# A change to a kernel

A Trainium2 kernel in Tile. Each change is traced through the code before it is run; then its result is given, and at the end why.

## The inputs

From the reference program:

~~~python
kernel_name = 'mk_adj_resnorm_d4_adj_512_239d31'
~~~

The reference program's inputs, by name, type and shape:

~~~text
x: float32 [3327, 512]
adj: int32 [3327, 3327]
L0_gnn_W: float32 [8, 512, 64]
L0_gnn_a1: float32 [8, 64]
L0_gnn_a2: float32 [8, 64]
L1_gnn_W_self: float32 [512, 512]
L1_gnn_b_self: float32 [512]
L1_gnn_W_nb: float32 [512, 512]
L1_gnn_b_nb: float32 [512]
L1_gnn_W_comb: float32 [1024, 512]
L1_gnn_b_comb: float32 [512]
L2_gnn_W_nb: float32 [512, 512]
L2_gnn_b_nb: float32 [512]
L2_gnn_W_line: float32 [512, 512]
L2_gnn_b_line: float32 [512]
L3_gnn_W: float32 [4, 128, 128]
L3_gnn_a: float32 [4, 256]
~~~

## The kernel

This version passes the check below. Parts that the changes do not touch are left out, as marked.

~~~python
from contextlib import ExitStack
import concourse.bass as bass
import concourse.tile as tile
from concourse import mybir
from concourse.masks import make_identity
from concourse._compat import with_exitstack
F32 = mybir.dt.float32
BF16 = mybir.dt.bfloat16
FP8 = mybir.dt.float8e4
F32R = mybir.dt.float32r
I32 = mybir.dt.int32
I8 = mybir.dt.int8
# ... lines 13 to 17 left out
AX = mybir.AxisListType
PSUM = bass.MemoryType.PSUM
DRAM = bass.MemoryType.DRAM
P = 128
BIG = 1e30
EPS = 1e-5
GAT_ALPHA = 0.2
# ... lines 25 to 48 left out
):
    nc = tc.nc
    N, D = x.shape
    NB = (N + P - 1) // P
    NP = NB * P
    LAST = N - (NB - 1) * P
    DC = D // P
    def row(src, n, rows=P):
        return bass.AP(tensor=src.tensor, offset=src.offset, ap=[[0, rows], [1, n]])
    const = ctx.enter_context(tc.tile_pool(name="const", bufs=1))
    dram = ctx.enter_context(tc.tile_pool(name="dram", bufs=1, space=DRAM))
    ident = const.tile([P, P], F32, name="ident")
# ... lines 61 to 67 left out
    ones = const.tile([P, 1], F32, name="ones")
# ... lines 69 to 76 left out
    deg = const.tile([P, NB], F32, name="deg")
# ... lines 78 to 107 left out
        mv = fin.tile([P, 2], F32, name="mv")
        nc.vector.bn_aggr(mv, st)
        rs = fin.tile([P, 1], F32, name="rs")
# ... lines 111 to 120 left out
        for c0 in range(0, n, P):
# ... lines 122 to 129 left out
        M = OUT + 1 if FUSED else OUT
        HM = H * M
        with ExitStack() as lay:
            keep = lay.enter_context(tc.tile_pool(name=lname + "keep", bufs=1))
# ... lines 134 to 144 left out
            with tc.tile_pool(name=lname + "pw", bufs=1) as wp, \
# ... lines 146 to 157 left out
                    pt = ps.tile([P, DC, P], F32, name="pt")
                    for c in range(DC):
                        nc.tensor.transpose(pt[:, c, :], xb[:, c * P:(c + 1) * P], ident)
                    xt = xp.tile([P, DC, P], F32, name="xt")
                    nc.scalar.copy(xt, pt)
                    pw = ps.tile([P, H, OUT], F32, name="pw")
                    pf = ps.tile([P, 2 * H], F32, name="pf")
# ... lines 165 to 218 left out
                    tc.tile_pool(name=lname + "sp", bufs=2, space=PSUM) as ps:
# ... lines 220 to 252 left out
                ps = pm.enter_context(tc.tile_pool(name=lname + "mp", bufs=2, space=PSUM))
# ... lines 254 to 267 left out
                        acc = ps.tile([P, 2, 512], F32, name="acc")
# ... lines 269 to 304 left out
                            pt = ps.tile([P, G, M], F32, name="pt", tag="tr")
# ... lines 306 to 323 left out
    def aggregate(lname, src, dst, edge, rrow, load_weights, dense):
        with ExitStack() as lay:
            one = lay.enter_context(tc.tile_pool(name=lname + "1", bufs=1))
            two = lay.enter_context(tc.tile_pool(name=lname + "2", bufs=2))
            three = lay.enter_context(tc.tile_pool(name=lname + "3", bufs=3))
            fin = lay.enter_context(tc.tile_pool(name=lname + "f", bufs=2))
            pa = lay.enter_context(tc.tile_pool(name=lname + "pa", bufs=1, space=PSUM))
            ps = lay.enter_context(tc.tile_pool(name=lname + "ps", bufs=2, space=PSUM))
# ... lines 332 to 335 left out
            for b0, nb in chunks(4):
                W = nb * P
# ... lines 338 to 341 left out
                acc = pa.tile([P, DC, 512], F32, name="acc")
# ... lines 343 to 349 left out
                at = two.tile([P, DC, 4 * P], F32, name="at")
                for c in range(DC):
                    nc.vector.tensor_mul(at[:, c, :W], acc[:, c, :W], rr[:, :W])
                xt = two.tile([P, DC, 4 * P], F32, name="xt")
                for c in range(DC):
                    pt = ps.tile([P, 512], F32, name="pt")
# ... lines 356 to 360 left out
        wt = one.tile([P, DC, D], F32, name=name)
# ... lines 362 to 364 left out
            pt = ps.tile([P, 512], F32, name="pt")
# ... lines 366 to 369 left out
    def l0_weights(wp, xp):
        H, _, OUT = l0_w.shape
# ... lines 372 to 375 left out
        for s, src in enumerate((l0_a1, l0_a2)):
# ... lines 377 to 384 left out
        wn = one.tile([P, DC, D], F32, name="wn")
# ... lines 386 to 388 left out
        bc = one.tile([P, D], F32, name="bc")
# ... lines 390 to 395 left out
    def l1_dense(one, fin, ps, weights, b0, nb, at, xt, xr, dst):
        ws, wn, wc, bc, bs = weights
        W = nb * P
# ... lines 399 to 401 left out
                pt = ps.tile([P, 512], F32, name="pt")
# ... lines 403 to 407 left out
            po = ps.tile([P, D], F32, name="po")
# ... lines 409 to 419 left out
        wn = transposed_weight(one, two, ps, l2_w_nb, "wn")
# ... lines 421 to 427 left out
        wn, wl, bn, bl = weights
# ... lines 429 to 431 left out
                po = ps.tile([P, D], F32, name="po")
# ... lines 433 to 444 left out
    def l3_weights(wp, xp):
        H, K, OUT = l3_w.shape
# ... lines 447 to 453 left out
        table = (((raw, r), (raw, i), (raw, j), (raw, k)),
# ... lines 455 to 466 left out
    gat("l3", xs_d[2], out, l3_w.shape[0], l3_w.shape[2], l3_weights, False)
HEAVY = ((0, 9, 1760, 120, 9, 3), (9, 18, 1792, 120, 9, 3), (18, 27, 1792, 120, 9, 3))
CAPS = (0, 2368, 1856, 1568, 1376, 1280, 1152, 1088, 1024, 992, 928, 896, 864, 832, 800, 768, 768, 736, 704,
        704, 672, 672, 672, 640, 640, 608)
SLOTS = (0, 48, 40, 40, 32, 32, 32, 32, 32) + (24,) * 17
# ... lines 472 to 485 stand in the diff
        self.cuts, self.room, self.K, self.rounds, self.at = cuts, room, K, rounds, at
        L = self.L = -(-room // P)
        self.idx = pool.tile([P, L], U32, name=f"idx{name}")
        self.dst = pool.tile([P, L], BF16, name=f"dst{name}")
        self.nmid = pool.tile([P, 1], F32, name=f"nmid{name}")
    def places(self, c):
        return min(P, self.room - c * P)
class Banks:
    def __init__(self, rest, **pools):
        self.rest, self.pools, self.shared = rest, pools, {}
    def tile(self, *args, **kw):
        tag = kw.pop("tag", kw["name"])
        tag = self.shared.get(tag, tag)
        return self.pools.get(tag, self.rest).tile(*args, tag=tag, **kw)
class Ring:
    def __init__(self, width, *tiles):
        self.parts = [t[:, :t.shape[1] // width * width].rearrange("p (n w) -> p n w", w=width) for t in tiles]
        self.part, self.at, self.live = 0, 0, []
    def ahead(self):
        left = self.parts[self.part].shape[1] - self.at
        return left if left > 1 else self.parts[(self.part + 1) % len(self.parts)].shape[1]
    def take(self, g):
        while self.at + g > self.parts[self.part].shape[1]:
            self.part, self.at = (self.part + 1) % len(self.parts), 0
        part, at = self.part, self.at
        self.at += g
        assert all(part != q or at + g <= a or a + n <= at for q, a, n in self.live)
        self.live.append((part, at, g))
        return self.parts[part][:, at:at + g, :]
    def done(self):
        self.live.pop(0)
class Stages:
    def __init__(self):
        self.live = []
    def add(self, stages):
        self.live.append(stages)
    def step(self):
        for stages in list(self.live):
            if next(stages, self) is self:
                self.live.remove(stages)
    def drain(self, between=lambda: None):
        while self.live:
            self.step()
            between()
@with_exitstack
def sparse_path(ctx, tc, flag_i, x, adj, l0_w, l0_a1, l0_a2, l1_w_self, l1_b_self, l1_w_nb, l1_b_nb,
                l1_w_comb, l1_b_comb, l2_w_nb, l2_b_nb, l2_w_line, l2_b_line, l3_w, l3_a, out):
    nc = tc.nc
    N, D = x.shape
    NB = (N + P - 1) // P
    NP = NB * P
    LAST = N - (NB - 1) * P
    DC = D // P
    HW = NP // 2
    assert LAST == P - 1 and NB % 2 == 0
    def row(src, n, rows=P):
        return bass.AP(tensor=src.tensor, offset=src.offset, ap=[[0, rows], [1, n]])
    def pool_in(lay, name, bufs=1, **kw):
        return lay.enter_context(tc.tile_pool(name=name, bufs=bufs, reuse_waits="tile", **kw))
    const = pool_in(ctx, "s_const")
    dram = ctx.enter_context(tc.tile_pool(name="s_dram", bufs=1, space=DRAM))
    keep = pool_in(ctx, "s_keep")
# ... lines 548 to 550 left out
        parts = HEAVY if b == 0 else ((0, SEGMENTS[b], CAPS[b], SLOTS[b], SEGMENTS[b], 1),)
        total = parts[-1][1]
        lists.append([])
        for q, (s0, s1, room, K, n, rounds) in enumerate(parts):
# ... lines 555 to 557 left out
    NL = sum(map(len, lists))
# ... lines 559 to 566 left out
    deg = keep.tile([P, NB], F32, name="deg")
# ... lines 568 to 570 left out
    def iota(name, n, dtype, step, base, mult, pool=const):
# ... lines 572 to 575 left out
    ident = const.tile([P, P], F32, name="s_ident")
# ... lines 577 to 579 left out
    ones = const.tile([P, P], F32, name="s_ones")
# ... lines 581 to 583 left out
    slot = iota("slot", KMAX, I16, 1, 0, 0)
# ... lines 585 to 591 left out
    before = const.tile([P, P], BF16, name="before")
# ... lines 593 to 596 left out
    step = const.tile([P, P], F32, name="step")
# ... lines 598 to 606 left out
    nc.gpsimd.memset(point5, 0.5)
    H0, _, OUT0 = l0_w.shape
    H3, _, OUT3 = l3_w.shape
    ROWS = N + 2
# ... lines 611 to 617 stand in the diff
    def store(dst_d, b, t, shift=0):
        for p0, p1 in rows_of(b):
            nc.sync.dma_start(dst_d[shift + b * P + p0:shift + b * P + p1, :], t[p0:p1])
    def load(t, src_d, b):
        if b == NB - 1:
            nc.gpsimd.memset(t[96:P, :], 0.0)
        for p0, p1 in rows_of(b):
            nc.sync.dma_start(t[p0:p1], src_d[b * P + p0:b * P + p1, :])
    def transposed(pool, ps, src, xsum=None, b=0):
        pt = ps.tile([P, DC, P], F32, name="pt", tag="tr")
        for c in range(DC):
            nc.tensor.transpose(pt[:, c, :], src[:, c * P:(c + 1) * P], ident)
        xt = pool.tile([P, DC, P], F32, name="xt")
# ... lines 631 to 639 left out
    def times(ps, xt, w):
        po = ps.tile([P, D], F32, name="po")
        for c in range(DC):
            nc.tensor.matmul(po, xt[:, c, :], w[:, c], start=c == 0, stop=c == DC - 1)
        return po
# ... lines 645 to 647 left out
        mv = fin.tile([P, 2], F32, name="mv")
# ... lines 649 to 651 left out
        for _ in range(AHEAD):
            yield
        rs = fin.tile([P, 1], F32, name="rs")
# ... lines 655 to 667 left out
        nc.scalar.activation(r0, r0, AF.Exp, scale=-0.5)
        yield
        return newton(fin, mv, r0)
    def newton(fin, mv, r0):
        rs = fin.tile([P, 1], F32, name="rs")
        nc.vector.scalar_tensor_tensor(rs, mv[:, 1:2], EPS, r0, ALU.add, ALU.mult)
        nc.vector.scalar_tensor_tensor(rs, rs, -0.5, r0, ALU.mult, ALU.mult)
        nc.vector.scalar_tensor_tensor(rs, rs, 1.5, r0, ALU.add, ALU.mult)
        return rs
    def pieces(t3, t, src=None):
        src = t if src is None else src
        nc.scalar.copy(t3[:, 0], src)
        yield
        nc.vector.tensor_sub(t, src, t3[:, 0])
        yield
# ... lines 683 to 692 stand in the diff
        nm = fin.tile([P, 1], F32, name="nm")
        nc.vector.scalar_tensor_tensor(nm, mv[:, 0:1], -1.0, rs, ALU.mult, ALU.mult)
        nc.scalar.activation(o, y, AF.Identity, bias=nm, scale=rs)
    def structure(big, mid, ps, m0):
# ... lines 697 to 708 left out
        def masks(b, ab):
# ... lines 710 to 717 left out
        for k, b in enumerate(order):
# ... lines 719 to 725 left out
                lone = mid.tile([P, 1], F32, name="lone")
                nc.vector.tensor_scalar(lone, deg[:, b:b + 1], 0.0, None, ALU.is_equal)
            for q, l in enumerate(lists[b]):
# ... lines 729 to 754 left out
                some = mid.tile([P, K], F32, name="some")
# ... lines 756 to 779 left out
                W = K + 2
# ... lines 781 to 806 left out
    def groups(ring, blocks=range(NB)):
# ... lines 808 to 827 left out
    def kept(sall, b, at, g):
        return None if sall is None or b == 0 else sall[:, first[b] + at:first[b] + at + g, :]
    def select(pool, which, c0, g, dtype=F32, s=None):
        kw = {} if s is None else dict(saturate=False)
        s = pool.tile([P, GROUP, P], dtype, name="sel") if s is None else s
        nc.vector.tensor_tensor(s[:, :g, :], lane1[:, None, :].to_broadcast([P, g, P]),
                                which[:, c0:c0 + g, None].to_broadcast([P, g, P]), ALU.is_equal, **kw)
        return s
    class Gat:
        def __init__(self, name, table, H, OUT, w, k):
            self.table, self.H, self.OUT, self.w, self.k = table, H, OUT, w, k
            self.M = OUT + 2
# ... lines 840 to 846 stand in the diff
                pw.append(ps.tile([P, self.w.shape[3]], F32, name="po"))
                for c in range(DC):
                    nc.tensor.matmul(pw[s], xt[:, c, :], self.w[:, c, s, :], start=c == 0, stop=c == DC - 1)
            return pw
# ... lines 851 to 857 stand in the diff
                nc.scalar.copy(self.fall[:, :2 * H, b].rearrange("p (k t h) -> p k t h", k=2, t=2)[:, :, s, :],
                               by_head[:, :, 0:OUT + 2:OUT + 1].rearrange("p h k -> p k h"))
            store(self.table, b, tb.rearrange("p h m -> p (h m)"), 2)
        def finish(self, pool, ps):
            H, OUT = self.H, self.OUT
            mean = pool.tile([1, H, self.M], F32, name="mean")
            xs = pool.tile([P, DC], F32, name="xs")
            nc.vector.tensor_reduce(xs, self.xsum, AX.X, ALU.add)
            pmean = ps.tile([1, D], F32, name="pmean", tag="po")
# ... lines 867 to 872 left out
            mx = pool.tile([P, n], F32, name="mx")
            f1, f2 = self.fall[:, :H, :], self.fall[:, H:2 * H, :]
# ... lines 875 to 880 left out
            pt = ps.tile([P, DC, P], F32, name="ptm", tag="tr")
            nc.tensor.transpose(pt[:n, 0, :], mx, ident)
            mc = pool.tile([n, 1], F32, name="mc")
            nc.vector.tensor_reduce(mc, pt[:n, 0, :], AX.X, ALU.max)
            dg = pool.tile([n, n], F32, name="dgm")
            nc.vector.tensor_scalar(dg, ident[:n, :n], mc, None, ALU.mult)
            pb = ps.tile([P, 512], F32, name="pb", tag="tr")
            nc.tensor.matmul(pb[:, :n], ones[:n, :], dg, start=True, stop=True)
            bc = pool.tile([P, n], F32, name="bc")
            nc.vector.tensor_copy(bc, pb[:, :n])
            nc.vector.tensor_copy(mean[:, :, OUT], bc[0:1, :H])
            nc.vector.tensor_scalar(mean[:, :, OUT + 1], bc[0:1, :H], GAT_ALPHA, None, ALU.mult)
# ... lines 893 to 899 stand in the diff
            u = self.fall[:, H:2 * H, :]
            v = self.fall[:, 2 * H:, :]
            nc.vector.tensor_sub(u, f1, sh)
            nc.vector.scalar_tensor_tensor(v, f1, GAT_ALPHA, sh, ALU.mult, ALU.subtract)
            for _ in pieces(self.own, self.fall[:, H:, :]):
                pass
            sp = pool.tile([P, H], F32, name="sp")
            nc.vector.tensor_add(sp, bc[:, :H], bc[:, H:2 * H])
            mxs = mx[:, 0:1]
            nc.vector.tensor_reduce(mxs, sp, AX.X, ALU.max)
# ... lines 910 to 980 stand in the diff
            H, OUT, M = self.H, self.OUT, self.M
            hh = H // 2
            G = gather(ring, self.table, l, c0, g)
            m = l.places(c0 + g - 1)
            for p0 in range(m, P, 32):
                nc.scalar.copy(G[p0:p0 + 32, g - 1].rearrange("p (h m) -> p h m", m=M)[:, :, OUT:],
                               zeros[p0:p0 + 32, :2 * H].rearrange("p (h s) -> p h s", s=2))
            far = sp.tile([P, GROUP * P], I16, name="far")
            nc.scalar.activation(far[:, :g * P], place[:, c0 * P:(c0 + g) * P], AF.Abs, bias=l.nmid, scale=2.0)
            yield
            have = kept(sall, b, at, g)
# ... lines 992 to 994 left out
            pg = pone.tile([P, 512], F32, name="pg")
# ... lines 996 to 1001 left out
            S = sp.tile([P, GROUP, P], F32, name="sel")
# ... lines 1003 to 1022 left out
            if at == 0:
                accs[b] = [pacc.tile([P, hh, M], F32, name="acc") for s in range(2)]
            for c in range(g):
                m = l.places(c0 + c)
                for s in range(2):
                    nc.tensor.matmul(accs[b][s], S[:m, c, :], G[:m, c, s * hh * M:(s + 1) * hh * M],
                                     start=at + c == 0, stop=at + c == chunks_of[b] - 1)
            ring.done()
            if at + g == chunks_of[b]:
                done(b, accs.pop(b))
        def summed(self, fin, acc, xb):
# ... lines 1034 to 1040 stand in the diff
            for s in range(2):
                for k in range(hh):
                    nc.scalar.activation(h[:, s, k], acc[s][:, k, :OUT], AF.Identity, scale=rden[:, s, k])
            hq = h.rearrange("p s h o -> p (s h o)")
            e = fin.tile([P, D], F32, name="e")
            nc.scalar.activation(e, hq, AF.Exp)
            yield
            nc.vector.scalar_tensor_tensor(hq, hq, 0.0, xb, ALU.max, ALU.add)
            nc.vector.scalar_tensor_tensor(e, e, 1.0, hq, ALU.min, ALU.add)
            mv = moments(fin, e)
            rs = yield from (rstd if self.k == 0 else power)(fin, mv)
            return e, mv, rs
    def by_heads(w, c, H):
        return w[:, c].rearrange("p s (h m) -> p s h m", h=H // 2)[:, :, :, 1:1 + D // H]
    def score_weights(w, tmp, a, H, OUT):
        hh = H // 2
# ... lines 1057 to 1065 left out
    row0 = wpool.tile([P, NB, P], FP8, name="row0")
    near0 = wpool.tile([P, NB, P], FP8, name="near0")
    xres = [wpool.tile([P, D], F32, name=f"xres{b}") for b in range(NB)]
    lay, listlay, wxlay = ExitStack(), ExitStack(), ExitStack()
    room = pool_in(ctx, "s_rows")
    rows = room.tile([P, RING], F32, name="gt", tag="ring")
    big = pool_in(listlay, "l0big")
    def lent(n, dtype=F32):
        nonlocal free
        at, free = free, free + n * mybir.dt.size(dtype) // 4
        return rows[:, at:free].bitcast(dtype)
    free = 0
# ... lines 1078 to 1080 left out
    wn = pool_in(lay, "l1wn", side="right").tile([P, DC, D], F32, name="wn1")
    work = Stages()
    with ExitStack() as pro:
# ... lines 1084 to 1088 left out
        ps = Banks(ps1, po=ps3, tr=ps2)
# ... lines 1090 to 1098 left out
        for s, src in enumerate((l0_a1, l0_a2)):
# ... lines 1100 to 1111 left out
        def fused_weights():
            wc = lent(2 * DC * D).rearrange("p (c o) -> p c o", o=D)
            nc.sync.dma_start(wc, l1_w_comb.rearrange("(c p) o -> p c o", p=P))
            bc = wp.tile([P, D], F32, name="bcomb")
# ... lines 1116 to 1120 left out
            for s, (src, o) in enumerate(((l1_w_self, wx), (l1_w_nb, wn))):
                for i in range(DC):
# ... lines 1123 to 1127 left out
                    po = times(ps, rt, wc[:, s * DC:(s + 1) * DC, :])
                    nc.scalar.copy(o[:, i, :], po)
            pb = ps.tile([P, D], F32, name="po")
            for k in range(2 * DC):
                bb = wp.tile([P, P], F32, name="bb", bufs=2)
                nc.vector.tensor_copy(bb, bs[:, k].to_broadcast([P, P]))
# ... lines 1134 to 1145 stand in the diff
            nc.vector.tensor_tensor_scan(so_far, m0, m0, 0.0, ALU.add, ALU.bypass)
            for o in (row0, near0):
                if o is near0:
                    nc.vector.scalar_tensor_tensor(near, so_far, KEEP, m0, ALU.is_le, ALU.mult)
                for c0 in range(0, NB, 8):
                    g = min(8, NB - c0)
                    yield
                    pt = banks.tile([P, 8, P], BF16, name="lp")
                    for c in range(g):
                        src = m0 if o is row0 else near
# ... lines 1156 to 1179 left out
    pools = (Ring(H0 * (OUT0 + 2), rows), pool_in(lay, "l0s", 2, side="right"),
             pool_in(lay, "l0pa", 4, space=PSUM), pool_in(lay, "l0p2", 2, space=PSUM))
    fin = pool_in(lay, "l0f", side="right")
    ps = pool_in(lay, "l0p1", 1, space=PSUM)
    banks.rest, banks.pools, banks.shared = ps, {}, dict(lp="tr", pv="po")
    accs, xin = {}, {}
    def layer0(b, acc):
        work.add(layer0_end(b, acc))
    def layer0_end(b, acc):
        yield
        x1 = xres[b]
        e, mv, rs = yield from g0.summed(fin, acc, x1)
        scaled_by_act(x1, e, fin, mv, rs)
# ... lines 1193 to 1200 stand in the diff
        yield
        zb = fin.tile([P, D], F32, name="tb")
        nc.scalar.copy(zb, times(ps, xt, wx))
        store(z1_d, b, zb)
    wn2 = None
    def transposed_weights():
        for src, o in ((l2_w_nb, wn2), (l2_w_line, wl2)):
            for k in range(DC):
# ... lines 1209 to 1212 left out
                pt = ps.tile([P, DC, P], F32, name="pt", tag="tr")
                for c in range(DC):
                    nc.tensor.transpose(pt[:, c, :], raw[:, c * P:(c + 1) * P], ident)
                nc.scalar.copy(o[:, :, k * P:(k + 1) * P], pt)
    w2lay = ExitStack()
    for k, item in enumerate(groups(pools[0], order)):
        while ready < order.index(item[0]):
            more()
        work.add(g0.group(item, pools, accs, layer0))
        work.step()
        more(2 if k % 8 == 0 else 1)
# ... lines 1224 to 1230 stand in the diff
            work.add(transposed_weights())
    work.drain()
    lay.close()
    ctx.enter_context(tc.manual_schedule())
    nc.vector.tensor_add(deg, half[:, 0, :], half[:, 1, :])
    nc.vector.tensor_scalar(rdeg, deg, 1.0, None, ALU.max)
# ... lines 1237 to 1240 left out
        for c0 in range(0, NB, GROUP):
            yield 0, None, c0, min(GROUP, NB - c0), c0
    def mixed():
        left, ahead = list(range(1, NB)), 0
        mean = sum(chunks_of[1:]) / len(left)
# ... lines 1246 to 1249 left out
    def mean_group(item, table, whole0, done, sall=None):
        b, l, c0, g, at = item
        n = NB if b == 0 else chunks_of[b]
        if b == 0:
            G = ring.take(g)
            for c in range(g):
                m = LAST if c0 + c == NB - 1 else P
                r0 = 2 + (c0 + c) * P
                nc.gpsimd.dma_start(G[:m, c, :], table[r0:r0 + m, :])
            yield
            S = sp.tile([P, GROUP, P], F32R, name="selr")
            nc.scalar.activation(S[:, :g], whole0[:, c0:c0 + g, :], AF.Identity)
# ... lines 1262 to 1284 stand in the diff
    ends = Stages()
    def both():
        work.step()
        ends.step()
    ring = Ring(2 * D, room.tile([P, RING], F32R, name="gm", tag="ring").bitcast(F32),
                aside.tile([P, MORE], F32R, name="gn", tag="aside").bitcast(F32))
    mlay = ExitStack()
    pacc = pool_in(mlay, "l1pa", 2, space=PSUM)
    left0 = [0]
    with ExitStack() as lay:
        fin = pool_in(lay, "l1f", 2)
        wp = pool_in(lay, "l2b")
        bn = wp.tile([P, D], F32, name="bn")
# ... lines 1298 to 1313 stand in the diff
            zb = xin.pop(b)
            y = fin.tile([P, D], F32, name="e")
            nc.vector.scalar_tensor_tensor(y, acc, rdeg[:, b:b + 1], zb, ALU.mult, ALU.add)
            nc.vector.tensor_add(y, y, bias1)
            nc.vector.scalar_tensor_tensor(y, y, 0.0, xres[b], ALU.max, ALU.add)
            mv = moments(fin, y)
            rs = yield from root(fin, mv)
            x2 = xres[b]
            scaled(x2, y, mv, rs)
            yield
            xt = transposed(xts, ps, x2)
            yield
            po = times(ps, xt, wn2)
# ... lines 1327 to 1345 stand in the diff
                nc.scalar.mul(y, acc0, rnear)
                yield
                nc.vector.scalar_tensor_tensor(y, y, SAGE_ALPHA, y, ALU.mult, ALU.max)
                nc.vector.tensor_add(xres[0], y, xres[0])
        def own_part(b, xt=None):
            yield
            if xt is None:
                xt = transposed(xts, ps, xres[b])
                yield
            po = times(ps, xt, wl2)
            yield
            xi = fin.tile([P, D], F32, name="xi")
            nc.vector.tensor_add(xi, po, bl)
            nc.vector.scalar_tensor_tensor(xi, xi, SAGE_ALPHA, xi, ALU.mult, ALU.max)
            nc.vector.tensor_add(xres[b], xi, xres[b])
        for items in (first_items(), groups(ring, range(1, NB))):
            for item in items:
                b, at = item[0], item[4]
# ... lines 1364 to 1370 stand in the diff
                both()
        while late or work.live or ends.live:
            if late and not work.live:
                ends.add(own_part(late.pop(0)))
# ... lines 1375 to 1385 stand in the diff
        def score_parts():
            Q = OUT3 // 4
            raw3 = wp.tile([P, H3, 4, Q], F32, name="raw3", tag="pr")
            nc.sync.dma_start(raw3.rearrange("p h s q -> p h (s q)"), l3_w.rearrange("h p o -> p h o"))
            a3 = wp.tile([P, 2, H3, OUT3], F32, name="a3")
            for s in range(2):
                nc.sync.dma_start(a3[:, s], bass.AP(tensor=l3_a.tensor, offset=l3_a.offset + s * OUT3,
                                                    ap=[[0, P], [2 * OUT3, H3], [1, OUT3]]))
            yield
            yield
            for c, parts in enumerate(((0, 1, 2, 3), (-1, 0, 3, -2), (-2, -3, 0, 1), (-3, 2, -1, 0))):
                yield
                for s, part in enumerate(parts):
                    o = by_heads(w3, c, H3)[:, :, :, s * Q:(s + 1) * Q]
                    src = raw3[:, :, abs(part), :].rearrange("p (s h) q -> p s h q", s=2)
# ... lines 1401 to 1408 left out
        def layer2_end(b, acc):
            yield
            y = xres[0]
            if b:
                y = fin.tile([P, D], F32, name="e")
                nc.scalar.mul(y, acc, rdeg[:, b:b + 1])
                yield
                nc.vector.scalar_tensor_tensor(y, y, SAGE_ALPHA, y, ALU.mult, ALU.max)
                nc.vector.tensor_add(y, y, xres[b])
            mv = moments(fin, y)
            rs = yield from root(fin, mv)
            scaled(xres[b], y, mv, rs)
# ... lines 1421 to 1429 stand in the diff
            if left0 and weights not in ends.live:
                ends.add(layer2_end(left0.pop(), None))
        while work.live or ends.live:
            both()
        assert not left0
        rows = room.tile([P, RING], F32, name="gr", tag="ring")
        extra = aside.tile([P, MORE], F32, name="gx", tag="aside")
# ... lines 1437 to 1445 stand in the diff
            ends.add(layer3_end(b, acc))
        def layer3_end(b, acc):
            yield
            e, mv, rs = yield from g3.summed(fin, acc, xres[b])
            o = fin.tile([P, D], F32, name="o")
            scaled_by_act(o, e, fin, mv, rs)
            store(out, b, o)
        def verdict():
# ... lines 1454 to 1462 left out
            room = fin.tile([P, NL], F32, name="room")
# ... lines 1464 to 1467 left out
            nc.vector.tensor_tensor(bad[:, 1, :], bad[:, 1, :], room, ALU.is_gt)
            tot = fin.tile([P, 2], F32, name="tot")
            nc.vector.tensor_reduce(tot[:, 0:1], bad, AX.XY, ALU.add)
            nc.vector.tensor_reduce(tot[:, 1:2], spread, AX.X, ALU.add)
            nc.vector.tensor_add(tot[:, 0:1], tot[:, 0:1], tot[:, 1:2])
            yield
            pt = pools[3].tile([P, 512], F32, name="pg")
# ... lines 1475 to 1496 stand in the diff
@with_exitstack
def kernel_body(ctx: ExitStack, tc: tile.TileContext, *args):
    nc = tc.nc
    pool = ctx.enter_context(tc.tile_pool(name="flagp", bufs=1))
# ... lines 1501 to 1509 left out
def kernel(**inputs):
# ... lines 1511 to 1517 left out
    for name in _INS:
        a = _np.ascontiguousarray(inputs[name])
        arrays[f"in_{name}_dram"] = a
        args.append(nc.dram_tensor(f"in_{name}_dram", a.shape, _mybir.dt.from_np(a.dtype), kind="ExternalInput").ap())
    for i, (shape, dtype) in enumerate(_OUTS):
        dt = _mybir.dt.from_np(_np.dtype(dtype))
        args.append(nc.dram_tensor(f"out_{i}_dram", shape, dt, kind="ExternalOutput").ap())
# ... lines 1525 to 1529 left out
~~~

## The check

Each version is built for the chip and then run in the instruction-level simulator with its race detector on. The run must end, and the outputs must be finite and agree with the reference within bounds. A version can fail by a data race, a semaphore race, a deadlock, NaN or inf, wrong values, a read of memory that it has not written, or a refusal by the build. The simulator fills memory that was never written with NaN and refuses most reads of bytes that still belong to an earlier tile. Tile gives a tile its slot at its first write; tiles of one tag take their slots in the order in which the code first writes them, while other ready work may be reordered; a deadlock over slots is found when the kernel is built.

## Change 1, to the kernel above

~~~diff
--- before.py
+++ after.py
@@ -472,14 +472,13 @@
 SEGMENTS = (0, 16, 12, 10, 9, 8, 8, 8, 7, 7, 7, 7, 7, 6, 6, 6, 6, 6, 6, 6, 6, 6, 6, 6, 6, 6)
 GROUP = 4
 SPAN = 10
-LATE = 10
-DENSE0 = 12
-DENSE = 2
+LATE = (16, 17, 18, 19, 20, 21, 22, 23)
 AHEAD = 2
 LATE0 = 16
+EARLY = 4
 FIRST = 3
 RING = 22 * 528
-MORE = 4096
+MORE = 3072
 RANGE = 60.0
 class EdgeList:
     def __init__(self, pool, name, cuts, room, K, rounds, at):
@@ -611,7 +610,7 @@
     t0_d = dram.tile([ROWS, H0 * (OUT0 + 2)], F32, name="t0_d")
     t1_d = dram.tile([ROWS, 2 * D], F32, name="t1_d")
     z1_d = dram.tile([NP, D], F32, name="z1_d")
-    t2_d = dram.tile([ROWS, 2 * D], F32, name="t2_d")
+    t2_d = dram.tile([ROWS, 3 * D], BF16, name="t2_d")
     t3_d = dram.tile([ROWS, H3 * (OUT3 + 2)], F32, name="t3_d")
     def rows_of(b):
         return [(0, P)] if b < NB - 1 else [(0, 112), (112, LAST)]
@@ -683,10 +682,6 @@
         nc.scalar.copy(t3[:, 1], t)
         yield
         nc.vector.tensor_sub(t3[:, 2], t, t3[:, 1])
-    def halves(t2, src):
-        nc.scalar.copy(t2[:, 0], src)
-        yield
-        nc.vector.tensor_sub(t2[:, 1], src, t2[:, 0].bitcast(F32))
     def scaled(o, y, mv, rs):
         nc.vector.tensor_scalar(o, y, mv[:, 0:1], rs, ALU.subtract, ALU.mult)
     def scaled_by_act(o, y, fin, mv, rs):
@@ -840,7 +835,7 @@
             self.fall = keep.tile([P, 3 * H, NB], F32, name=name + "fall")
             self.own = keep.tile([P, 3, 2 * H, NB], BF16, name=name + "own")
             self.xsum = keep.tile([P, DC, NB], F32, name=name + "xsum")
-            self.up, self.low = [keep.tile([P, H, NB], F32, name=name + x) for x in ("up", "low")] if k else (None,) * 2
+            self.opened = False
         def products(self, ps, xt):
             pw = []
             for s in range(2):
@@ -851,7 +846,7 @@
         def write(self, b, pool, pw):
             H, OUT = self.H, self.OUT
             hh = H // 2
-            tb = pool.tile([P, H, self.M], F32, name="tg")
+            tb = pool.tile([P, H, self.M], F32, name="tg", **({} if self.k == 0 else dict(bufs=1)))
             for s in range(2):
                 by_head = pw[s].rearrange("p (h m) -> p h m", h=hh)
                 nc.scalar.copy(tb[:, s * hh:(s + 1) * hh, :], by_head[:, :, 1:])
@@ -893,7 +888,8 @@
             for r in range(2):
                 nc.sync.dma_start(self.table[r:r + 1, :], mean.rearrange("p h m -> p (h m)"))
             if self.k:
-                wide = self.factors(pool, bc, f2)
+                wide = self.reach(pool, bc)
+                self.close_first(pool, ps, mean)
             sh = pool.tile([P, H, NB], F32, name="sh")
             nc.vector.tensor_tensor(sh, f1, bc[:, :H, None].to_broadcast([P, H, NB]), ALU.add)
             nc.vector.scalar_tensor_tensor(sh, sh, GAT_ALPHA, sh, ALU.mult, ALU.max)
@@ -910,71 +906,94 @@
             if self.k:
                 nc.vector.tensor_tensor(mxs, mxs, wide, ALU.max)
             nc.vector.tensor_scalar(spread[:, self.k:self.k + 1], mxs, RANGE, None, ALU.is_gt)
-        def factors(self, pool, bc, f2):
+        def most(self, pool, f1, f2):
             H = self.H
             far = pool.tile([P, H], F32, name="farz")
-            nc.vector.tensor_add(far, bc[:, :H], bc[:, 2 * H:3 * H])
-            most = pool.tile([P, 4], F32, name="most")
+            nc.vector.tensor_add(far, f1, f2)
+            most = pool.tile([P, 2], F32, name="most", bufs=3)
             nc.vector.tensor_reduce(most[:, 0:1], far, AX.X, ALU.max)
-            nc.vector.tensor_reduce(most[:, 1:3], bc[:, :2 * H].rearrange("p (s h) -> p s h", s=2), AX.X, ALU.max)
-            nc.vector.tensor_reduce(most[:, 3:4], bc[:, 2 * H:], AX.X, ALU.max)
+            nc.vector.tensor_reduce(most[:, 1:2], f2, AX.X, ALU.max)
             nc.vector.tensor_scalar(most[:, 0:1], most[:, 0:1], 0.0, 1.0 - GAT_ALPHA, ALU.max, ALU.mult)
             nc.vector.scalar_tensor_tensor(most[:, 0:1], most[:, 1:2], GAT_ALPHA, most[:, 0:1], ALU.mult, ALU.add)
-            nc.vector.tensor_scalar(self.up, f2, most[:, 0:1], None, ALU.subtract)
-            nc.vector.tensor_scalar(self.low, f2, GAT_ALPHA, most[:, 0:1], ALU.mult, ALU.subtract)
-            for t in (self.up, self.low):
-                nc.scalar.activation(t, t, AF.Exp)
+            return most[:, 0:1]
+        def reach(self, pool, bc):
+            H = self.H
+            most = self.most(pool, bc[:, 2 * H:3 * H], bc[:, :H])
             wide = pool.tile([P, 1], F32, name="wide")
-            nc.vector.scalar_tensor_tensor(wide, most[:, 2:3], GAT_ALPHA, most[:, 0:1], ALU.mult, ALU.add)
-            nc.vector.scalar_tensor_tensor(wide, most[:, 3:4], 1.0 - GAT_ALPHA, wide, ALU.mult, ALU.add)
+            ends = pool.tile([P, 2], F32, name="endsz")
+            nc.vector.tensor_reduce(ends[:, 0:1], bc[:, H:2 * H], AX.X, ALU.max)
+            nc.vector.tensor_reduce(ends[:, 1:2], bc[:, 2 * H:], AX.X, ALU.max)
+            nc.vector.scalar_tensor_tensor(wide, most, 2.0, self.nmost, ALU.mult, ALU.add)
+            nc.vector.scalar_tensor_tensor(wide, ends[:, 0:1], GAT_ALPHA, wide, ALU.mult, ALU.add)
+            nc.vector.scalar_tensor_tensor(wide, ends[:, 1:2], 1.0 - GAT_ALPHA, wide, ALU.mult, ALU.add)
             return wide
-        def first_block(self, pool, ps, pacc, mp, none, done, room):
-            H, OUT, M = self.H, self.OUT, self.M
+        def open_first(self, pool, ps, pacc):
+            H, OUT = self.H, self.OUT
             hh = H // 2
-            dg = pool.tile([P, H, P], F32, name="wt")
+            pt = ps.tile([P, DC, P], F32, name="ptm", tag="tr")
+            mx = pool.tile([P, 2 * H], F32, name="mx0")
+            nc.vector.tensor_copy(mx, self.fall[:, :2 * H, 0])
+            nc.tensor.transpose(pt[:2 * H, 0, :], mx, ident)
+            yield
+            mc = pool.tile([2 * H, 1], F32, name="mc0")
+            nc.vector.tensor_reduce(mc, pt[:2 * H, 0, :], AX.X, ALU.max)
+            dg = pool.tile([2 * H, 2 * H], F32, name="dg0")
+            nc.vector.tensor_scalar(dg, ident[:2 * H, :2 * H], mc, None, ALU.mult)
+            pb = ps.tile([P, 512], F32, name="pb", tag="tr")
+            nc.tensor.matmul(pb[:, :2 * H], ones[:2 * H, :], dg, start=True, stop=True)
+            yield
+            bc = pool.tile([P, 2 * H], F32, name="bc0")
+            nc.vector.tensor_copy(bc, pb[:, :2 * H])
+            self.nmost = pool.tile([P, 1], F32, name="nmost", bufs=1)
+            nc.vector.tensor_scalar(self.nmost, self.most(pool, bc[:, :H], bc[:, H:]), -1.0, None, ALU.mult)
+            yield
+            wt = pool.tile([P, H, P], F32, name="wt")
             for h in range(H):
-                nc.vector.tensor_scalar(dg[:, h, :], ident, self.fall[:, h, 0:1], None, ALU.mult)
-            pf = ps.tile([P, H * P], F32, name="pf", tag="pg")
-            nc.tensor.matmul(pf, ones, dg.rearrange("p h i -> p (h i)"), start=True, stop=True)
-            f1 = pool.tile([P, H, P], F32, name="f1b", bufs=1)
-            nc.scalar.activation(f1, pf.rearrange("p (h i) -> p h i", i=P), AF.Exp, scale=1.0 - GAT_ALPHA)
-            pl = ps.tile([P, H * P], F32, name="pl", tag="pg")
-            nc.tensor.matmul(pl[0:1, :P], none, ident, start=True, stop=True)
-            lone = pool.tile([P, H, P], F32, name="wt")[0:1, 0, :]
+                nc.vector.tensor_scalar(wt[:, h, :], ident, self.fall[:, h, 0:1], None, ALU.mult)
+            pf = ps.tile([P, H * P], F32, name="pf", tag="tr")
+            nc.tensor.matmul(pf, ones, wt.rearrange("p h i -> p (h i)"), start=True, stop=True)
+            yield
+            self.f1b = pool.tile([P, H, P], F32, name="f1b", bufs=1)
+            nc.scalar.activation(self.f1b, pf.rearrange("p (h i) -> p h i", i=P), AF.Exp, scale=1.0 - GAT_ALPHA)
+            none = pool.tile([1, 2, hh, OUT + 1], F32, name="nil", tag="wt")
+            nc.vector.memset(none, 0.0)
+            self.acc = [pacc.tile([P, hh, OUT + 1], F32, name=f"acc0{s}") for s in range(2)]
+            for s in range(2):
+                nc.tensor.matmul(self.acc[s], ones[0:1, :], none[:, s], start=True, stop=False)
+            self.opened = True
+        def first_block(self, b, pool, pw, G):
+            H, OUT = self.H, self.OUT
+            hh = H // 2
+            m = LAST if b == NB - 1 else P
+            ul = pool.tile([P, H, 2], F32, name="ul")
+            for s in range(2):
+                by_head = pw[s].rearrange("p (h m) -> p h m", h=hh)
+                nc.scalar.activation(ul[:, s * hh:(s + 1) * hh, :], by_head[:, :, OUT + 1:], AF.Exp, bias=self.nmost)
+                nc.scalar.copy(G[:, s * hh:(s + 1) * hh, :OUT], by_head[:, :, 1:OUT + 1])
+            mask = pool.tile([P, P], F32, name="mk", bufs=1)
+            nc.scalar.activation(mask, row0[:, b, :], AF.Identity)
+            yield
+            wt = pool.tile([P, H, P], F32, name="wt")
+            for h in range(H):
+                nc.vector.tensor_scalar(wt[:m, h, :], self.f1b[:m, h, :], ul[:m, h, 0:1], ul[:m, h, 1:2],
+                                        ALU.mult, ALU.max)
+            nc.vector.tensor_mul(wt[:m], wt[:m], mask[:m, None, :].to_broadcast([m, H, P]))
+            yield
+            for h in range(H):
+                nc.tensor.matmul(self.acc[h // hh][:, h % hh, :], wt[:m, h, :], G[:m, h, :], start=False, stop=False)
+        def close_first(self, pool, ps, mean):
+            H, OUT = self.H, self.OUT
+            hh = H // 2
+            nl = pool.tile([P, 1], F32, name="nl")
+            nc.vector.tensor_scalar(nl, deg[:, 0:1], 0.0, None, ALU.is_equal)
+            pl = ps.tile([P, 512], F32, name="pl", tag="tr")
+            nc.tensor.matmul(pl[0:1, :P], nl, ident, start=True, stop=True)
+            lone = pool.tile([1, P], F32, name="lone")
             nc.scalar.copy(lone, pl[0:1, :P])
-            held = [t.rearrange("p (h m) -> p h m", m=M) for t in
-                    (room[:, q * H * M:(q + 1) * H * M] for q in range(GROUP))]
-            G = held[-1]
-            nc.sync.dma_start(G[0:1].rearrange("p h m -> p (h m)"), self.table[0:1, :])
-            nc.scalar.copy(G[0:1, :, OUT], ones[0:1, :H])
-            acc = [pacc.tile([P, hh, M], F32, name="acc") for s in range(2)]
+            G = self.spare[0]
+            nc.scalar.copy(G[0:1, :, :OUT], mean[:, :, :OUT])
             for s in range(2):
-                nc.tensor.matmul(acc[s], lone, G[0:1, s * hh:(s + 1) * hh, :], start=True, stop=False)
-            masks = [None]
-            def unit(c):
-                m = LAST if c == NB - 1 else P
-                G = held[c % GROUP]
-                nc.sync.dma_start(G[:m].rearrange("p h m -> p (h m)"), self.table[2 + c * P:2 + c * P + m, :])
-                yield
-                if c % 4 == 0:
-                    masks[0] = mp.tile([P, 4, P], F32, name="mk")
-                    n = min(4, NB - c)
-                    nc.scalar.activation(masks[0][:, :n, :], row0[:, c:c + n, :], AF.Identity)
-                mask = masks[0]
-                wt = pool.tile([P, H, P], F32, name="wt")
-                for h in range(H):
-                    nc.vector.tensor_scalar(wt[:m, h, :], f1[:m, h, :], self.up[:m, h, c:c + 1],
-                                            self.low[:m, h, c:c + 1], ALU.mult, ALU.max)
-                nc.vector.tensor_mul(wt[:m], wt[:m], mask[:m, c % 4, None, :].to_broadcast([m, H, P]))
-                nc.scalar.copy(G[:m, :, OUT], ones[:m, :H])
-                yield
-                for h in range(H):
-                    nc.tensor.matmul(acc[h // hh][:, h % hh, :OUT + 1], wt[:m, h, :], G[:m, h, :OUT + 1],
-                                     start=False, stop=h % hh == hh - 1 and c == NB - 1)
-                if c == NB - 1:
-                    done(0, acc)
-            for c in range(NB):
-                yield unit(c)
+                nc.tensor.matmul(self.acc[s], lone, G[0:1, s * hh:(s + 1) * hh, :], start=False, stop=True)
         def group(self, item, pools, accs, done, sall=None):
             b, l, c0, g, at = item
             ring, sp, pacc, pone = pools
@@ -1034,7 +1053,7 @@
             H, OUT = self.H, self.OUT
             hh = H // 2
             rden = fin.tile([P, 2, hh, 1], F32, name="rden")
-            h = fin.tile([P, 2, hh, OUT], F32, name="h")
+            h = fin.tile([P, 2, hh, OUT], F32, name="h", tag="wt")
             for s in range(2):
                 nc.vector.tensor_scalar(rden[:, s], acc[s][:, :, OUT:OUT + 1], 1e-30, None, ALU.max)
             nc.vector.reciprocal(rden, rden)
@@ -1134,12 +1153,13 @@
                 nc.tensor.matmul(pb, bb, wc[:, k, :], start=k == 0, stop=k == 2 * DC - 1)
             nc.vector.tensor_add(bias1, pb, bc)
         def first_rows():
-            blank = lent(D)
-            nc.gpsimd.memset(blank, 0.0)
-            for t in (t1_d, t2_d):
-                for r in range(2):
-                    for k in range(2):
-                        nc.sync.dma_start(t[r:r + 1, k * D:(k + 1) * D], blank[0:1, :])
+            zeros16 = lent(3 * D, BF16)
+            nc.gpsimd.memset(zeros16, 0.0)
+            zero = zeros16[0:1, :]
+            for r in range(2):
+                for k in range(2):
+                    nc.sync.dma_start(t1_d[r:r + 1, k * D:(k + 1) * D], zeros16[0:1, :2 * D].bitcast(F32))
+                nc.sync.dma_start(t2_d[r:r + 1, :], zero)
             so_far = lent(NP, I16)
             nc.gpsimd.memset(rows[:, free:], 0.0)
             near = so_far.bitcast(BF16)
@@ -1193,8 +1213,9 @@
         xt = transposed(fin, ps, x1)
         yield
         t2 = fin.tile([P, 2, D], F32R, name="t2", bufs=2)
-        for _ in halves(t2, times(ps, xt, wn)):
-            pass
+        po = times(ps, xt, wn)
+        nc.scalar.copy(t2[:, 0], po)
+        nc.vector.tensor_sub(t2[:, 1], po, t2[:, 0].bitcast(F32))
         store(t1_d, b, t2.bitcast(F32).rearrange("p s d -> p (s d)"), 2)
         if b >= NB - LATE0:
             return
@@ -1224,7 +1245,6 @@
         if ready == NB - 1 and wn2 is None:
             listlay.close()
             aside = pool_in(ctx, "s_more")
-            sp = pool_in(ctx, "s_sel", 3)
             wp = pool_in(w2lay, "l2w")
             wn2 = wp.tile([P, DC, D], F32, name="wn2")
             wl2 = wp.tile([P, DC, D], F32, name="wl2")
@@ -1262,23 +1282,26 @@
         else:
             G = gather(ring, table, l, c0, g)
             yield
-            if sall is not None:
-                have = select(sp, l.dst, c0, g, BF16, kept(sall, b, at, g))
-                yield
-            S = sp.tile([P, GROUP, P], F32R, name="selr")
             if sall is None:
+                S = sp.tile([P, GROUP, P], F32R, name="selr")
                 nc.vector.tensor_tensor(S[:, :g], lane1[:, None, :].to_broadcast([P, g, P]),
                                         l.dst[:, c0:c0 + g, None].to_broadcast([P, g, P]), ALU.is_equal)
             else:
-                nc.scalar.activation(S[:, :g], have, AF.Identity)
+                S = select(sp, l.dst, c0, g, BF16, kept(sall, b, at, g))
+                if l.places(c0 + g - 1) < P:
+                    few = sp.tile([P, P], BF16, name="few")
+                    nc.scalar.activation(few, S[:, g - 1], AF.Identity)
         yield
         if at == 0:
             accs[b] = pacc.tile([P, D], F32, name="acc")
         for c in range(g):
             m = l.places(c0 + c) if b else LAST if c0 + c == NB - 1 else P
-            for k in range(2):
-                nc.tensor.matmul(accs[b], S[:m, c, :], G[:m, c, k * D:(k + 1) * D].bitcast(F32R),
-                                 start=at + c + k == 0, stop=k == 1 and at + c == n - 1)
+            chosen = few[:m] if b and sall and m < P else S[:m, c, :]
+            parts = G[:m, c, :] if sall else G[:m, c, :].bitcast(F32R)
+            top = parts.shape[1] // D - 1
+            for k in range(top + 1):
+                nc.tensor.matmul(accs[b], chosen, parts[:, k * D:(k + 1) * D],
+                                 start=at + c + k == 0, stop=k == top and at + c == n - 1)
         ring.done()
         if at + g == n:
             done(b, accs.pop(b))
@@ -1298,16 +1321,21 @@
         nc.sync.dma_start(bn, row(l2_b_nb, D))
         bl = wp.tile([P, D], F32, name="bl")
         nc.sync.dma_start(bl, row(l2_b_line, D))
+        sp = pool_in(lay, "l1s", 3)
         ps = pool_in(lay, "l1ps", 2, space=PSUM)
+        acc0 = pool_in(lay, "l1p0", space=PSUM).tile([P, D], F32, name="acc0")
         xts = pool_in(lay, "l1xt", 3)
-        acc0 = pool_in(lay, "l1p0", space=PSUM).tile([P, D], F32, name="acc0")
-        early, late = list(range(NB - LATE0, NB)), []
+        early, late = list(range(NB - LATE0, NB - LATE0 + EARLY)), []
         def self_part(b):
             yield
             xt = transposed(xts, ps, xres[b])
             yield
-            zb = fin.tile([P, D], F32, name="tb")
+            zb = xin.get(b)
+            if zb is None:
+                zb = fin.tile([P, D], F32, name="tb")
             nc.scalar.copy(zb, times(ps, xt, wx))
+            if b in xin:
+                return
             store(z1_d, b, zb)
         def layer1_end(b, acc):
             yield
@@ -1327,19 +1355,17 @@
             yield
             tb = fin.tile([P, D], F32, name="tb")
             nc.vector.tensor_add(tb, po, bn)
-            t2 = fin.tile([P, 2, D], F32R, name="t2", bufs=1)
-            if b < NB - LATE:
+            t3 = fin.tile([P, 3, D], BF16, name="t3")
+            if b not in LATE:
                 ends.add(own_part(b, xt))
             else:
                 late.append(b)
-            yield from halves(t2, tb)
-            store(t2_d, b, t2.bitcast(F32).rearrange("p s d -> p (s d)"), 2)
-            S = fin.tile([P, P], F32R, name="nearr")
-            nc.scalar.activation(S, near0[:, b, :], AF.Identity)
+            yield from pieces(t3, tb)
+            store(t2_d, b, t3.rearrange("p s d -> p (s d)"), 2)
             yield
             m = LAST if b == NB - 1 else P
-            for k in range(2):
-                nc.tensor.matmul(acc0, S[:m], t2[:m, k], start=b + k == 0, stop=b == NB - 1 and k == 1)
+            for k in range(3):
+                nc.tensor.matmul(acc0, near0[:m, b, :], t3[:m, k], start=b + k == 0, stop=b == NB - 1 and k == 2)
             if b == NB - 1:
                 yield
                 y = fin.tile([P, D], F32, name="e")
@@ -1364,7 +1390,10 @@
                 if at == 0:
                     assert b not in early
                     xin[b] = fin.tile([P, D], F32, name="zb", bufs=3)
-                    load(xin[b], z1_d, b)
+                    if b < NB - LATE0 + EARLY:
+                        load(xin[b], z1_d, b)
+                    else:
+                        ends.add(self_part(b))
                 work.add(mean_group(item, t1_d, row0, lambda b, acc: ends.add(layer1_end(b, acc))))
                 if early:
                     ends.add(self_part(early.pop(0)))
@@ -1375,11 +1404,14 @@
             both()
     w2lay.close()
     wxlay.close()
+    ring = Ring(3 * D, room.tile([P, RING], F32, name="gl", tag="ring").bitcast(BF16),
+                aside.tile([P, MORE], F32, name="gk", tag="aside").bitcast(BF16))
     sall = pool_in(ctx, "s_all").tile([P, first[NB], P], FP8, name="sall")
     with ExitStack() as lay:
         fin = pool_in(lay, "l2f", 2)
-        ps4 = pool_in(lay, "l2p4", 4, space=PSUM)
-        ps = Banks(pool_in(lay, "l2p2", 2, space=PSUM), po=ps4)
+        sp = pool_in(lay, "l2s", 1)
+        ps = pool_in(lay, "l2p2", 2, space=PSUM)
+        pacc0 = pool_in(lay, "l2p0", space=PSUM)
         wp = pool_in(lay, "l3w")
         w3 = wp.tile([P, DC, 2, (D + 3 * H3) // 2], F32, name="w3")
         g3 = Gat("g3", t3_d, H3, OUT3, w3, 1)
@@ -1421,9 +1453,25 @@
             yield
             xt = transposed(fin, ps, xres[b], g3.xsum, b)
             yield
+            while b and not (g3.opened and g3.spare):
+                yield
+            G = g3.spare.pop(0)
             pw = g3.products(ps, xt)
             yield
             g3.write(b, fin, pw)
+            if b == 0:
+                yield from g3.open_first(fin, ps, pacc0)
+            yield from g3.first_block(b, fin, pw, G)
+            g3.spare.append(G)
+        def layer3_end(b, acc):
+            yield
+            e, mv, rs = yield from g3.summed(fin, acc, xres[b])
+            o = fin.tile([P, D], F32, name="o", tag="e")
+            scaled_by_act(o, e, fin, mv, rs)
+            store(out, b, o)
+        g3.spare = [fin.tile([P, H3, OUT3 + 1], F32, name="g2", bufs=2) for _ in range(2)]
+        for t in g3.spare:
+            nc.vector.memset(t[:, :, OUT3:], 1.0)
         for item in groups(ring, mixed()):
             work.add(mean_group(item, t2_d, None, lambda b, acc: ends.add(layer2_end(b, acc)), sall))
             both()
@@ -1437,9 +1485,12 @@
         for t in (rows, extra):
             nc.gpsimd.memset(t, 0.0)
         g3.finish(fin, ps)
+        end0 = layer3_end(0, g3.acc)
+        for _ in end0:
+            pass
     mlay.close()
     with ExitStack() as lay:
-        pools = (Ring(H3 * (OUT3 + 2), rows, extra[:, :MORE - GROUP * H3 * (OUT3 + 2)]), pool_in(lay, "l3s", 3),
+        pools = (Ring(H3 * (OUT3 + 2), rows, extra), pool_in(lay, "l3s", 3),
                  pool_in(lay, "l3pa", 4, space=PSUM), pool_in(lay, "l3p1", 3, space=PSUM))
         fin = pool_in(lay, "l3f", 2)
         def layer3(b, acc):
@@ -1475,22 +1526,9 @@
             nc.tensor.matmul(pt[0:1, 0:1], tot[:, 0:1], ones[:, 0:1], start=True, stop=True)
             nc.vector.tensor_copy(flag_i, pt[0:1, 0:1])
         nc.scalar.preload_act_table_set("natural_log_exp_and_others")
-        nl = fin.tile([P, 1], F32, name="nl")
-        nc.vector.tensor_scalar(nl, deg[:, 0:1], 0.0, None, ALU.is_equal)
-        units = g3.first_block(pool_in(lay, "l3d", 2), pools[3], pools[2], pool_in(lay, "l3pm", 1, space=PSUM),
-                               nl, layer3, extra[:, MORE - GROUP * H3 * (OUT3 + 2):])
-        dense = Stages()
-        def steps(n):
-            for _ in range(n):
-                unit = next(units, None)
-                if unit is not None:
-                    dense.add(unit)
-                dense.step()
         ends.add(verdict())
-        steps(DENSE0)
         for item in groups(pools[0], range(1, NB)):
             work.add(g3.group(item, pools, accs, layer3, sall))
-            steps(DENSE)
             both()
         while work.live or ends.live:
             both()
~~~

### Trace

1. Hunks in order.
- Constants: `LATE` becomes a tuple, `EARLY = 4`, `MORE` 4096 to 3072, `DENSE*` removed.
- `t2_d` becomes BF16 `[ROWS, 3*D]`; `halves` is removed.
- `Gat`: `up`/`low` are dropped, `opened` is added; `write` gives `tg` bufs=1 for k=1; `finish` calls `reach` and `close_first`; `first_block` is split into `open_first`, per-block `first_block`, `close_first`.
- `summed`: `h` takes tag `wt`.
- `first_rows`: BF16 zeros. The layer-0 `t2` pair is inlined; `sp` moves into the layer scopes.
- `mean_group`: FP8 selection against BF16 parts, with `few`.
- Layer 1: fewer `early`, `self_part` into `xin`, `t3` pieces, `near0` used directly.
- Layer 2: new BF16 ring; PSUM `po` goes from 4 slots to 2; `pacc0` is added; `layer2_end` gets a waiting loop, `g3.spare` of two tiles, and a local `layer3_end`.
- Layer 3: the dense units are removed.

2. Sizes. `RING = 22 * 528` and the one-bank `[P, D]` accumulators fit D=512, H0=8, DC=4. `SEGMENTS` has 26 entries, so NB=26. `pf` is `[P, H*P]` F32 and must fit one 2 KiB bank; `L3_gnn_W` is `[4, 128, 128]`, so H3=4, OUT3=128, hh=2, and it does.

3. Zero rows. `lent(3 * D, BF16)` is 768 words; `zeros16[0:1, :2 * D].bitcast(F32)` is 512 floats, which matches a D-wide piece of `t1_d`. Rows 0 and 1 of `t2_d` get 1536 BF16. Shapes agree.

4. Layer-2 ring: 11616*2 = 23232 BF16, divided by 1536, is 15 slots; 3072*2/1536 is 4 slots. An item takes its slots in its first step and calls `ring.done()` in its third, so at most three groups are live. The assertion in `take` holds for groups of at most 4.

5. `mean_group`: is `few` always set when read? Only the last chunk of a list has `places < P`, and the same condition on `c0 + g - 1` creates it. For layer 1 `sall` is None, so `top` = 1 and F32R operands remain; for layer 2 `top` = 2. FP8 against BF16 in one matmul: the Trainium skill does not say that mixing is refused.

6. Accumulator of block 0: `start=True` with a zero operand clears the bits of each bank, covers all 2*129 columns, and every later matmul uses `start=False`. `acc00` and `acc01` are separate tiles, hence separate banks. The skill's PSUM page says a `first_mm` clears the whole bank's bits; here no second group shares those banks, so sums survive.

7. PSUM count in layer 2: `l1pa` 2, `l2p2` tags `tr` and `po` 2 each, `l2p0` 2. That is 8 banks, exactly full. But `po` now has two slots, and `products` takes both for one block.

8. Score columns: `by_head` has 262/2 = 131 columns: f1, 128 values, f2, 0.2*f2. `by_head[:, :, OUT + 1:]` gives the last two, matching `ul[..., 0:1]` and `1:2`. The shift `nmost` is common to all weights of block 0, so it cancels. Values are consistent.

9. `self_part` into `xin`: for a block of 5 or 6 chunks in two items, its write is traced in its third step; `xin.pop` runs two steps after the last matmul. The write precedes the read.

10. The waiting loop: `xt = transposed(fin, ps, xres[b])`, `yield`, then `while b and not (g3.opened and g3.spare): yield`. The `xt` tile is written before the wait and read only in `g3.products` after it. `fin` is `pool_in(lay, "l2f", 2)`, so two `xt` slots exist. Question: how many blocks can wait with an unread `xt`?

11. When does block 0 open? `score_parts` has six visible yields, so if it enters `ends` before the loop it finishes at step 7 or later; its end and its insertion are left out. Then `layer2_end(left0.pop(), None)` is added. With r yields in `root`, its n-th step is: 1 the first yield, 3+r `xt`, 4+r products, 5+r write and the start of `open_first`, then four yields, and 9+r sets `opened`. That is loop step 16+r or later.

12. When do the others reach `xt`? A block whose last item is number j runs its matmul at step j+2; its end starts there, spends one extra yield after `nc.scalar.mul`, and writes `xt` at step j+5+r. `chunks_of` runs from 19 for block 1 to 5 for block 25, mean about 8. The order inside `mixed` is partly left out, but `ahead` and `mean` indicate balancing large blocks against small ones. Block 1 then small ones gives j = 5, 7, 9, 11, so `xt` at 10+r, 12+r, 14+r, 16+r.

13. So at step 14+r a third block writes `xt` while two earlier ones hold theirs unread, and block 0 opens only at 16+r or later. Block 0's own `xt` comes and goes at 10+r and 11+r, or later. The copy into the third `xt` is `nc.scalar.copy` on ScalarE, or an instruction beside it. It waits for a slot freed by `products` of a waiting block, which is traced only after `opened`.

14. Can the order be changed to escape? This part is under `tc.manual_schedule()`, so the code order is taken as issue order. ScalarE's queue is strict FIFO on the skill's TensorE page. The copy blocks it; behind it stand the `f1b` activation and the ScalarE copies of `write`. In the code the waiting blocks' products come after the opening. TensorE's own MATMULs stay in program order too, so the released-by instruction cannot pass. That is a cycle.

15. A second place of the same kind: a G returned to `spare` lets two waiting blocks run `products` in one step. The second needs both `po` slots, whose readers (`write`, `first_block`) are traced one step later. If a transposed copy on ScalarE for a further block stands in between, PE waits for ScalarE and ScalarE for PE. Formerly `ps4` gave four `po` slots.

16. Remaining: `o` under tag `e` has two slots for `e` and `o`; `close_first` takes `self.spare[0]` after all ends have drained, and its column of ones comes from the memset of `t[:, :, OUT3:]`. `end0` runs after `g3.finish`, with the accumulators stopped.

17. Weighing: the arithmetic, bits and shapes hold on the printed lines. The wait placed after the `xt` write, with two slots and an opening eleven or so steps after block 0 starts, should run out of slots. The uncertain part is the hidden order of `mixed` and the hidden start of the weights; an order of several large blocks first could escape. The forecast is a deadlock over slots, met at build.

Verdict before the run: it deadlocks (chance of passing: 36 in 100).

### Result

The version deadlocked.

~~~text
DeadlockException: Deadlock detected!
Tile xt_11519 (needed by I-11520, InstActivation from kernel.py::635) is waiting for a slot of tag 'xt' (without tag= or offset=, a tile's tag is its name) of pool 'l2f' (bufs=2); all of that tag's slots are held by xt_11341, xt_11429.
If the tiles on a line above must be live at the same time, raise bufs= for their tag or give some of them another tag.
  line 1563, in kernel: with _tile.TileContext(nc) as tc:
~~~

## Trying a fix

Steps 10 to 14 found it: xt_11341 and xt_11429 fill tag 'xt' of 'l2f' (bufs=2), and xt_11519 waits at the activation I-11520. A repair must make blocks wait before they write `xt`, and take `G` there so that two spares bound the holders.

~~~diff
--- before.py
+++ after.py
@@ -1452,9 +1452,9 @@
             scaled(xres[b], y, mv, rs)
             yield
-            xt = transposed(fin, ps, xres[b], g3.xsum, b)
-            yield
             while b and not (g3.opened and g3.spare):
                 yield
             G = g3.spare.pop(0)
+            xt = transposed(fin, ps, xres[b], g3.xsum, b)
+            yield
             pw = g3.products(ps, xt)
             yield
~~~

A waiting block now holds only `xres[b]`, and the two tiles of `g3.spare` admit at most two holders of `xt`, which is its slot count. Block 0 finds a spare because the others wait for `opened`. Admissions should fall in separate steps, so each block's `write` and `first_block` read its two `po` slots before the next block's products. No space is added. Hidden schedule details or a later fault in layer 3 remain the risk; a pass is likelier. Chance of passing: 76 in 100.

The patched version passed the check.

The run confirms that the slots of `xt` no longer close a cycle and that no other fault in the check was hidden behind them; the patched version was not run on a chip. The patch cures the fault and keeps all parts of the change. The "must" in the try is too strong: more slots for `xt`, which the message proposes, could also break the cycle. It gives up transposing a block while it waits and holds each `G` one step longer. The two `po` slots rest only on step spacing; no line guards them.

## Why change 1 failed

A tile takes its slot at its first write, by the check's description, and keeps it until its last use, so under `tc.manual_schedule()`, where the code order is the issue order, a generator should not write a pool tile before an open-ended wait and read it after that wait unless the tag has a slot for each generator that can hold such a tile at once. Before the change `layer2_end` ran `products` one step after `transposed`, with no wait between, so the read that frees the slot always followed soon in the code.

On a chip. The build stops while the instructions are being ordered, so no program exists and nothing reaches a chip.

The trace in hindsight. Steps 10 to 14 reached the cause. Step 9 is false in "`xin.pop` runs two steps after the last matmul": `layer1_end` is added inside `work.step()`, takes its first yield in the same `both()`, and pops one step later; the write still comes first. Step 15 is false in "a G returned to `spare` lets two waiting blocks run `products` in one step": each takes one by `g3.spare.pop(0)`, so one G admits one block. The patched version passed with two `po` slots and no further guard.

Step 12's item order rests on left-out `mixed` lines; step 17's "eleven or so" guesses the yields of `root`. The result settles that the hidden order did not escape.

To carry over. When a staged generator gains an open-ended wait, check which pool tiles it has already written there and will still read afterwards, and compare the number of generators that can wait with that tag's `bufs`.
